# A change to a kernel

A Trainium2 kernel in Tile for eight cores. Each change is traced through the code before it is run; then its result is given, and at the end why.

## The inputs

From the reference program:

~~~python
kernel_name = 'mk_perceiver_d1_seqx_r4_427319'
~~~

The reference program's inputs, by name, type and shape, before any split over the cores:

~~~text
x: bfloat16 [16, 64, 256]
ctx_1024: bfloat16 [16, 1601, 256]
L0_xattn_Wq: bfloat16 [256, 1024]
L0_xattn_Wkv: bfloat16 [256, 2048]
L0_xattn_Wo: bfloat16 [1024, 256]
L0_xattn_ln_g: bfloat16 [256]
L0_xattn_ln_b: bfloat16 [256]
L0_attn_q_heads: bfloat16 [256, 256]
L0_attn_k_heads: bfloat16 [256, 256]
L0_attn_v_heads: bfloat16 [256, 256]
L0_attn_output_proj: bfloat16 [256, 256]
L0_ffn_Wgate: bfloat16 [256, 8]
L0_ffn_bgate: bfloat16 [8]
L0_ffn_W1: bfloat16 [8, 256, 512]
L0_ffn_b1: bfloat16 [8, 512]
L0_ffn_W2: bfloat16 [8, 256, 512]
L0_ffn_b2: bfloat16 [8, 512]
L0_ffn_Wg: bfloat16 [8, 512, 512]
L0_ffn_bg: bfloat16 [8, 512]
L0_ffn_Wl: bfloat16 [8, 512, 512]
L0_ffn_bl: bfloat16 [8, 512]
L0_ffn_W3: bfloat16 [8, 512, 256]
L0_ffn_b3: bfloat16 [8, 256]
~~~

## The kernel

This version passes the check below.

~~~python
import concourse.bass as bass
from contextlib import contextmanager
import concourse.tile as tile
from concourse import mybir
FP32 = mybir.dt.float32
BF16 = mybir.dt.bfloat16
I32 = mybir.dt.int32
ALU = mybir.AluOpType
ACTF = mybir.ActivationFunctionType
RANKS = [list(range(8))]
ALL = ("core_a", "core_b", "hbm")
def input_shard_spec():
    e3 = (ALL, None, None)
    e2 = (ALL, None)
    return {
        "x": e3,
        "ctx_1024": e3,
        "L0_ffn_W1": e3,
        "L0_ffn_W2": e3,
        "L0_ffn_Wg": e3,
        "L0_ffn_Wl": e3,
        "L0_ffn_W3": e3,
        "L0_ffn_b1": e2,
        "L0_ffn_b2": e2,
        "L0_ffn_bg": e2,
        "L0_ffn_bl": e2,
        "L0_ffn_b3": e2,
    }
def kernel(tc, ins, outs):
    nc = tc.nc
    out = outs[0]
    LOOK = 2
    DEN = 1e30
    NK, NT, TAIL, TPAD, EPS = 1601, 13, 65, 80, 1e-5
    with (
        tc.sbuf_pool(name="const", bufs=1) as cp,
        tc.sbuf_pool(name="big", bufs=1) as bp,
        tc.sbuf_pool(name="work", bufs=2) as wp,
        tc.sbuf_pool(name="att", bufs=5) as ap_,
        tc.psum_pool(name="ps_s", bufs=3) as pss,
        tc.psum_pool(name="ps_acc", bufs=1) as psa,
        tc.psum_pool(name="ps_t", bufs=3) as pst,
    ):
        def ps(name):
            return pss.tile([128, 512], FP32, name=name, tag="s")
        def pt(name, dt=FP32):
            return pst.tile([128, 512 if dt == FP32 else 1024], dt, name=name, tag="t")
        zz = cp.tile([128, 512], BF16, name="zz")
        onesc = cp.tile([128, 1], BF16, name="onesc")
        tiny = cp.tile([1, 8], FP32, name="tiny")
        nc.vector.memset(tiny[:], 0.0)
        nc.scalar.activation(tiny[:, 4:8], tiny[:, 0:4], ACTF.Exp)
        nc.vector.memset(zz[:], 0.0)
        xf = cp.tile([128, 256], BF16, name="xf")
        wkv = bp.tile([128, 2, 2048], BF16, name="wkv")
        wq = bp.tile([128, 2, 1024], BF16, name="wq")
        gb = cp.tile([128, 2, 2], BF16, name="gb")
        wkv_d = ins["L0_xattn_Wkv"].rearrange("(h p) n -> p h n", p=128)
        wq_d = ins["L0_xattn_Wq"].rearrange("(h p) n -> p h n", p=128)
        ctx_sb = [bp.tile([128, NT, 256], BF16, name=f"ctx{b}") for b in range(2)]
        xh = [bp.tile([128, NT, 256], BF16, name=f"xh{b}") for b in range(2)]
        xhT = [bp.tile([128, NT, 2, 128], BF16, name=f"xhT{b}") for b in range(2)]
        ctx_d = [ins["ctx_1024"][b, 0:1536, :].rearrange("(p k) d -> p k d", p=128) for b in range(2)]
        def ctx_load(eng, b, k0, k1):
            if k0 < 12:
                eng.dma_start(out=ctx_sb[b][:, k0:min(k1, 12), :], in_=ctx_d[b][:, k0:min(k1, 12), :])
            if k1 == NT:
                eng.dma_start(out=ctx_sb[b][0:TAIL, 12, :], in_=ins["ctx_1024"][b, 1536:NK, :])
        wo = bp.tile([128, 8, 256], BF16, name="wo")
        WA = ("q_heads", "k_heads", "v_heads", "output_proj")
        wa = bp.tile([128, 4, 2, 256], BF16, name="wa")
        waA = bp.tile([128, 4, 2, 2, 128], BF16, name="waA")
        w1 = bp.tile([128, 2, 512], BF16, name="w1")
        w2 = bp.tile([128, 2, 512], BF16, name="w2")
        wg = bp.tile([128, 4, 512], BF16, name="wg")
        wl = bp.tile([128, 4, 512], BF16, name="wl")
        w3 = bp.tile([128, 4, 256], BF16, name="w3")
        fb = cp.tile([128, 4, 4], BF16, name="fb")
        wg9 = cp.tile([128, 2, 9], BF16, name="wg9")
        bg9 = cp.tile([128, 9], BF16, name="bg9")
        b3 = cp.tile([1, 2, 256], BF16, name="b3")
        with tc.manual_schedule(engines={mybir.EngineType.SP}):
            nc.sync.dma_start(out=xf[:], in_=ins["x"].rearrange("b s d -> (b s) d"))
            nc.sync.dma_start(out=wkv[:, :, 0:512], in_=wkv_d[:, :, 0:512])
            ctx_load(nc.sync, 0, 0, 2)
            nc.sync.dma_start(out=wq[:, :, 0:512], in_=wq_d[:, :, 0:512])
            ctx_load(nc.sync, 0, 2, 4)
            nc.sync.dma_start(out=wkv[:, :, 512:1024], in_=wkv_d[:, :, 512:1024])
            nc.sync.dma_start(out=wq[:, :, 512:1024], in_=wq_d[:, :, 512:1024])
            ctx_load(nc.sync, 0, 4, 8)
            nc.sync.dma_start(out=gb[:, 1, :], in_=ins["L0_xattn_ln_b"].rearrange("(h p) -> p h", p=128))
            ctx_load(nc.sync, 0, 8, 13)
            nc.sync.dma_start(out=wkv[:, :, 1024:2048], in_=wkv_d[:, :, 1024:2048])
            ctx_load(nc.sync, 1, 0, 6)
            ctx_load(nc.sync, 1, 6, 13)
            nc.sync.dma_start(out=wo[:], in_=ins["L0_xattn_Wo"].rearrange("(t p) n -> p t n", p=128))
        nc.scalar.dma_start(out=gb[:, 0, :], in_=ins["L0_xattn_ln_g"].rearrange("(h p) -> p h", p=128))
        ident = cp.tile([128, 128], BF16, name="ident")
        mm = cp.tile([128, 2, 256], BF16, name="mm")
        tk = cp.tile([128, 2, 256], BF16, name="tk")
        tv = cp.tile([128, 2, 256], BF16, name="tv")
        cmask = cp.tile([128, 64], BF16, name="cmask")
        cmask8 = cp.tile([128, 8, 64], BF16, name="cmask8")
        keep = cp.tile([128, 8, 64], BF16, name="keep")
        hmask = cp.tile([128, 8, 64], BF16, name="hmask")
        cst = [cp.tile([128, NT, 6], FP32, name=f"cst{b}") for b in range(2)]
        cmv = [cp.tile([128, NT, 2], FP32, name=f"cmv{b}") for b in range(2)]
        crs = [cp.tile([128, NT], FP32, name=f"crs{b}") for b in range(2)]
        gbf = cp.tile([128, 2], FP32, name="gbf")
        mhalf = cp.tile([128, 8], FP32, name="mhalf")
        def warm(n):
            wt = ps("warm")
            for _ in range(n):
                nc.tensor.matmul(wt[:], lhsT=zz[:, 0:128], rhs=zz[:], start=True, stop=True)
        warm(6)
        def rsqrt_ops(dst, var, p, n, tag):
            v = wp.tile([128, n], FP32, name="rv" + tag)
            if tag == "l":
                V = nc.vector
                y = wp.tile([128, n], FP32, name="ry" + tag)
                t = wp.tile([128, n], FP32, name="rt" + tag)
                u = wp.tile([128, n], FP32, name="ru" + tag)
                V.tensor_scalar(out=v[p], in0=var, scalar1=EPS, scalar2=None, op0=ALU.add)
                V.tensor_scalar(out=y[p].bitcast(I32), in0=v[p].bitcast(I32), scalar1=-0.5, scalar2=float(0x5F3759DF), op0=ALU.mult, op1=ALU.add)
                V.scalar_tensor_tensor(out=t[p], in0=y[p], scalar=y[p], in1=v[p], op0=ALU.mult, op1=ALU.mult)
                V.tensor_scalar(out=u[p], in0=t[p], scalar1=0.375, scalar2=-1.25, op0=ALU.mult, op1=ALU.add)
                V.tensor_tensor(out=u[p], in0=u[p], in1=t[p], op=ALU.mult)
                yield V.scalar_tensor_tensor(out=dst, in0=u[p], scalar=1.875, in1=y[p], op0=ALU.add, op1=ALU.mult)
                return
            yield nc.gpsimd.tensor_scalar(out=v[p], in0=var, scalar1=EPS, scalar2=None, op0=ALU.add)
            yield nc.gpsimd.tensor_tensor(out=dst, in0=v[p], in1=mhalf[p, 0:n], op=ALU.pow)
        def layernorm(dst, src, p, tag):
            st = wp.tile([128, 6], FP32, name="st" + tag)
            mv = wp.tile([128, 2], FP32, name="mv" + tag)
            rs = wp.tile([128, 1], FP32, name="rs" + tag)
            nc.vector.bn_stats(st[p], src)
            nc.vector.bn_aggr(mv[p], st[p])
            for _ in rsqrt_ops(rs[p], mv[p, 1:2], p, 1, "l"):
                pass
            nc.vector.tensor_scalar(out=dst, in0=src, scalar1=mv[p, 0:1], scalar2=rs[p], op0=ALU.subtract, op1=ALU.mult)
        def transposes(dst, src, p, nblk, eng):
            n = p.stop - p.start
            t_ = pt("ptr", BF16)
            for i in range(nblk):
                nc.tensor.transpose(t_[:, i * n:(i + 1) * n], src[:, i * 128:(i + 1) * 128], ident[p, p])
            eng(dst, t_[:, 0:nblk * n].rearrange("p (i n) -> p i n", i=nblk))
        full = slice(0, 128)
        xn = cp.tile([128, 256], BF16, name="xn")
        xnT = cp.tile([128, 2, 128], BF16, name="xnT")
        qT = cp.tile([128, 2, 8, 64], BF16, name="qT")
        wkT = cp.tile([128, 8, 256], BF16, name="wkT")
        QT = bp.tile([128, 2, 2, 16, 64], BF16, name="QT")
        def wkT_part(j):
            pw = pt("pw")
            for t in range(2):
                for hd in range(2):
                    nc.tensor.matmul(pw[:, t * 256:(t + 1) * 256], lhsT=wkv[:, hd, (2 * j + t) * 128:(2 * j + t + 1) * 128],
                                     rhs=tk[:, hd, :], start=(hd == 0), stop=(hd == 1))
            nc.scalar.copy(wkT[:, 2 * j:2 * j + 2, :], pw[:].rearrange("p (t n) -> p t n", t=2))
        def q_part(b, g, eng=None):
            pq = pt("pq")
            for t in range(4):
                for hd in range(2):
                    nc.tensor.matmul(pq[:, t * 64:(t + 1) * 64], lhsT=wq[:, hd, (4 * g + t) * 128:(4 * g + t + 1) * 128],
                                     rhs=xnT[:, hd, 64 * b:64 * b + 64], start=(hd == 0), stop=(hd == 1))
            dst, src = qT[:, b, 4 * g:4 * g + 4, :], pq[:, 0:256].rearrange("p (t n) -> p t n", t=4)
            if eng:
                eng.tensor_scalar(out=dst, in0=src, scalar1=0.125, scalar2=None, op0=ALU.mult)
            else:
                nc.scalar.activation(dst, src, ACTF.Copy, scale=0.125)
        def q_both():
            pq = pt("pq")
            for t in range(4):
                for hd in range(2):
                    nc.tensor.matmul(pq[:, t * 128:(t + 1) * 128], lhsT=wq[:, hd, (4 + t) * 128:(5 + t) * 128],
                                     rhs=xnT[:, hd, :], start=(hd == 0), stop=(hd == 1))
            for b in range(2):
                nc.scalar.activation(qT[:, b, 4:8, :], pq[:].rearrange("p (t c n) -> p c t n", t=4, c=2)[:, b], ACTF.Copy, scale=0.125)
        def Q_both(par, half):
            pQ = ps("pQ")
            o = 64 * par
            for i in range(4):
                nc.tensor.matmul(pQ[:, i * 128:(i + 1) * 128], lhsT=wkT[o:o + 64, 4 + i, half * 128:half * 128 + 128],
                                 rhs=qT[o:o + 64, :, 4 + i, :], start=True, stop=True)
            for b in range(2):
                dst = QT[:, half, b, 8:16, :].rearrange("p (t two) q -> p two t q", two=2)[:, par]
                nc.scalar.copy(dst, pQ[:].rearrange("p (t c q) -> p c t q", t=4, c=2)[:, b])
        def Q_part(b, g, odd=None):
            for par in range(2):
                pQ = ps("pQ")
                o = 64 * par
                for half in range(2):
                    for i in range(4):
                        nc.tensor.matmul(pQ[:, half * 256 + i * 64:half * 256 + (i + 1) * 64],
                                         lhsT=wkT[o:o + 64, 4 * g + i, half * 128:half * 128 + 128],
                                         rhs=qT[o:o + 64, b, 4 * g + i, :], start=True, stop=True)
                dst = QT[:, :, b, 8 * g:8 * g + 8, :].rearrange("p f (t two) q -> p f two t q", two=2)[:, :, par]
                (odd if odd and par else nc.scalar.copy)(dst, pQ[:].rearrange("p (f t q) -> p f t q", f=2, t=4))
        def stats_ops(b, k0, k1):
            for k in range(k0, k1):
                np_ = 128 if k < 12 else TAIL
                yield nc.vector.bn_stats(cst[b][0:np_, k, :], ctx_sb[b][0:np_, k, :])
            for k in range(k0, k1):
                np_ = 128 if k < 12 else TAIL
                yield nc.vector.bn_aggr(cmv[b][0:np_, k, :], cst[b][0:np_, k, :])
        def chain_ops(b, k0, k1):
            return rsqrt_ops(crs[b][:, k0:k1], cmv[b][:, k0:k1, 1], full, k1 - k0, f"c{k1 - k0}")
        def apply(b, k0, k1):
            for k in range(k0, k1):
                np_ = 128 if k < 12 else TAIL
                nc.vector.tensor_scalar(out=xh[b][0:np_, k, 0:255], in0=ctx_sb[b][0:np_, k, 0:255],
                                        scalar1=cmv[b][0:np_, k, 0:1], scalar2=crs[b][0:np_, k:k + 1],
                                        op0=ALU.subtract, op1=ALU.mult)
        def pe_T(b, k0, k1):
            t_ = pt("ptx", BF16)
            for k in range(k0, k1):
                np_ = 128 if k < 12 else TPAD
                for hd in range(2):
                    c = ((k - k0) * 2 + hd) * 128
                    nc.tensor.transpose(t_[:, c:c + np_], xh[b][0:np_, k, hd * 128:(hd + 1) * 128], ident[0:np_, 0:np_])
            def copy():
                kf = min(k1, 12)
                last = nc.vector.tensor_copy(xhT[b][:, k0:kf, :, :].rearrange("p k h r -> p (k h r)"), t_[:, 0:(kf - k0) * 256])
                if k1 == NT:
                    last = nc.vector.tensor_copy(xhT[b][:, 12, :, 0:TPAD], t_[:, (12 - k0) * 256:(13 - k0) * 256].rearrange("p (h r) -> p h r", h=2)[:, :, 0:TPAD])
                return last
            return copy
        def dma_T(b, k0, k1):
            kf = min(k1, 12)
            nc.sync.dma_start_transpose(
                out=xhT[b][:, k0:kf, :, :].rearrange("p k h r -> p (k h) r"),
                in_=xh[b][:, k0:kf, :].rearrange("p k d -> p (k d)"))
            if k1 == NT:
                nc.sync.dma_start_transpose(out=xhT[b][:, 12, :, 0:TPAD], in_=xh[b][0:TPAD, 12, :])
        done = object()
        def run(*gens):
            gens = list(gens)
            while gens:
                for g in list(gens):
                    if next(g, done) is done:
                        gens.remove(g)
        outT = bp.tile([128, 8, 128], BF16, name="outT")
        UNITS = [(0, 0), (0, 1), (1, 0), (1, 1)]
        OTs = {}
        rcs = cp.tile([128, 32], FP32, name="rcs")
        STEPS = [(u, kt) for u in range(4) for kt in range(NT)]
        ENGS = (mybir.EngineType.PE, mybir.EngineType.Activation, mybir.EngineType.DVE, mybir.EngineType.Pool, mybir.EngineType.SP)
        ats, accs = {}, {}
        bad = cp.tile([1, 1], I32, name="bad")
        def rows(kt):
            return 128 if kt < 12 else TAIL
        def x_scores(i):
            u, kt = STEPS[i]
            b, hh = UNITS[u]
            sp = ps("sp")
            for half in range(2):
                nc.tensor.matmul(sp[0:rows(kt), :], lhsT=xhT[b][:, kt, half, 0:rows(kt)],
                                 rhs=QT[:, half, b, hh * 8:hh * 8 + 8, :].rearrange("p h q -> p (h q)"), start=(half == 0), stop=(half == 1))
            return sp
        def x_exp(i, at):
            m = rows(STEPS[i][1])
            nc.scalar.activation(at[0:m, :], x_scores(i)[0:m, :], ACTF.Exp)
        def x_acc():
            return [psa.tile([128, 512], FP32, name=f"acc{i_}", tag=f"acc{i_}") for i_ in range(2)]
        def x_pv(i, at, acc):
            u, kt = STEPS[i]
            m = rows(kt)
            for half in range(2):
                nc.tensor.matmul(acc[half][:], lhsT=xh[UNITS[u][0]][0:m, kt, half * 128:(half + 1) * 128], rhs=at[0:m, :],
                                 start=(kt == 0), stop=(kt == NT - 1))
        def x_out(acc, OT):
            nc.vector.tensor_copy(OT[0][:], acc[0][:])
            nc.scalar.copy(OT[1][:], acc[1][:])
        def x_max():
            for u in range(4):
                b, hh = UNITS[u]
                mx = wp.tile([128, 512], FP32, name="mx")
                for kt in range(NT):
                    m = rows(kt)
                    sp = x_scores(u * NT + kt)
                    if kt == 0:
                        nc.vector.tensor_copy(mx[:], sp[:])
                    else:
                        nc.vector.tensor_tensor(out=mx[0:m, :], in0=mx[0:m, :], in1=sp[0:m, :], op=ALU.max)
                mrow = wp.tile([1, 512], FP32, name="mrow")
                nc.gpsimd.tensor_reduce(out=mrow[:], in_=mx[:], axis=mybir.AxisListType.C, op=ALU.max)
                nrow = wp.tile([1, 512], BF16, name="nrow")
                nc.vector.tensor_scalar(out=nrow[:], in0=mrow[:], scalar1=-1.0, scalar2=None, op0=ALU.mult)
                nc.gpsimd.dma_start(out=QT[127:128, 1, b, hh * 8:hh * 8 + 8, :].rearrange("p h q -> p (h q)"), in_=nrow[:])
        def main_x(safe=False):
            ops = []
            for i in range(len(STEPS) + LOOK):
                if i < len(STEPS):
                    ops.append((0, i))
                ops.append((1, i - LOOK) if i >= LOOK else None)
            ops = [o for o in ops if o]
            for n in reversed(range(len(ops) - 1)):
                if ops[n][0] == 1 and ops[n][1] > 0 and STEPS[ops[n][1]][1] == 0:
                    ops[n], ops[n + 1] = ops[n + 1], ops[n]
            for kind, i in ops:
                u, kt = STEPS[i]
                if kind == 0:
                    ats[i] = ap_.tile([128, 512], BF16, name="at")
                    x_exp(i, ats[i])
                else:
                    if kt == 0:
                        accs[u] = x_acc()
                    x_pv(i, ats[i], accs[u])
                    if kt == NT - 1:
                        OTs[u] = [wp.tile([128, 512], BF16, name=f"OT{i_}") for i_ in range(2)]
                        x_out(accs[u], OTs[u])
                        start(evac_tail(u, safe), 3)
                yield
        bg = []
        defer = []
        def start(gen, wait=0):
            bg.append([gen, wait])
        def tick():
            for t in list(bg):
                t[1] -= 1
                if t[1] <= 0:
                    w = next(t[0], done)
                    if w is done:
                        bg.remove(t)
                    else:
                        t[1] = w
        def drive(main, n=None):
            while n is None or n > 0:
                late_ops = defer[:]
                defer.clear()
                fin_ = next(main, done) is done
                if not fin_:
                    tick()
                for f in late_ops:
                    f()
                if fin_:
                    return
                if n is not None:
                    n -= 1
        def flush():
            while bg:
                tick()
        def po_mm(u, g, OT):
            b, hh = UNITS[u]
            r = slice(64 * b, 64 * b + 64)
            po = pt("po")
            for i in range(4):
                h = hh * 8 + g * 4 + i
                for half in range(2):
                    nc.tensor.matmul(po[r, i * 65:(i + 1) * 65], lhsT=OT[half][:, (g * 4 + i) * 64:(g * 4 + i + 1) * 64],
                                     rhs=wv2[:, half, h, :], start=(half == 0), stop=(half == 1))
            po3 = po[r, 0:260].rearrange("p (h e) -> p h e", e=65)
            rc = rcs[:, hh * 8 + g * 4:hh * 8 + g * 4 + 4]
            nc.vector.reciprocal(rc[r].unsqueeze(2), po3[:, :, 64:65])
            otm = wp.tile([128, 4, 64], BF16, name="otm")
            nc.vector.tensor_tensor(out=otm[r], in0=po3[:, :, 0:64], in1=rc[r].unsqueeze(2).to_broadcast([64, 4, 64]), op=ALU.mult)
            return otm
        def po_T(u, g, otm):
            b, hh = UNITS[u]
            r = slice(64 * b, 64 * b + 64)
            t0 = hh * 4 + g * 2
            transposes(outT[:, t0:t0 + 2, r], otm[r].rearrange("p h e -> p (h e)"), r, 2, nc.vector.tensor_copy)
        def evac_tail(u, safe):
            b, hh = UNITS[u]
            r = slice(64 * b, 64 * b + 64)
            m0 = po_mm(u, 0, OTs[u])
            m1 = po_mm(u, 1, OTs[u])
            if hh == 1:
                py = pt("py")
                for t in range(4):
                    nc.tensor.matmul(py[r, 0:256], lhsT=outT[:, t, r], rhs=wo[:, t, :], start=(t == 0), stop=False)
            yield 3
            po_T(u, 0, m0)
            po_T(u, 1, m1)
            yield 2
            if hh == 1:
                yield from tail(b, py, safe)
        wv2 = bp.tile([128, 2, 16, 65], BF16, name="wv2")
        def wv2_pv(jt, n):
            pv = pt("pv")
            for hd in range(2):
                nc.tensor.matmul(pv[:], lhsT=tv[:, hd, jt * 128:(jt + 1) * 128],
                                 rhs=wkv[:, hd, 1024 + n * 512:1024 + (n + 1) * 512], start=(hd == 0), stop=(hd == 1))
            nc.scalar.copy(wv2[:, jt, 8 * n:8 * n + 8, 0:64], pv[:].rearrange("p (h e) -> p h e", e=64))
        CH = [(0, 1), (1, 2), (2, 3), (3, 4), (4, 6), (6, 8), (8, 10), (10, 13)]
        with tc.manual_schedule(engines={mybir.EngineType.Pool, mybir.EngineType.DVE, mybir.EngineType.PE, mybir.EngineType.Activation}):
            nc.gpsimd.memset(mhalf[:], -0.5)
            nc.gpsimd.memset(ident[:], 1.0)
            nc.gpsimd.affine_select(out=ident[:], in_=ident[:], compare_op=ALU.is_equal, fill=0.0,
                                    base=0, pattern=[[-1, 128]], channel_multiplier=1)
            nc.gpsimd.memset(mm[:, 1, 0:128], 0.0)
            nc.vector.memset(mm[:, 0, 128:256], 0.0)
            nc.vector.tensor_copy(mm[:, 0, 0:128], ident[:])
            nc.vector.tensor_copy(mm[:, 1, 128:256], ident[:])
            nc.gpsimd.affine_select(out=mm[:, 1, :], in_=mm[:, 1, :], compare_op=ALU.not_equal, fill=-1.0,
                                    base=-127, pattern=[[0, 256]], channel_multiplier=1)
            nc.vector.memset(mm[:, :, 255:256], 0.0)
            nc.scalar.copy(gbf[:], gb[:, 0, :])
            for hd in range(2):
                nc.scalar.activation(tk[:, hd, :], mm[:, hd, :], ACTF.Copy, scale=gbf[:, hd:hd + 1])
            for b in range(2):
                nc.gpsimd.memset(xh[b][64:96, 12, :], 0.0)
                nc.gpsimd.memset(xh[b][:, :, 255:256], 1.0)
                nc.gpsimd.memset(cmv[b][:, 12, :], 1.0)
            layernorm(xn[:], xf[:], full, "x")
            wkT_part(0)
            run(stats_ops(0, *CH[0]))
            run(chain_ops(0, *CH[0]))
            transposes(xnT[:], xn[:], full, 2, nc.vector.tensor_copy)
            wkT_part(1)
            st1 = stats_ops(0, *CH[1])
            next(st1)
            q_part(0, 0, nc.vector)
            warm(1)
            run(st1)
            run(chain_ops(0, *CH[1]))
            apply(0, *CH[0])
            Q_part(0, 0)
            pend = pe_T(0, *CH[0])
            wkT_part(2)
            q_both()
            main = main_x()
            def prep0():
                nc.gpsimd.tensor_copy(tv[:], tk[:])
                nc.gpsimd.tensor_copy(tv[:, :, 255:256], gb[:, 1, :].unsqueeze(2))
                nc.gpsimd.memset(wv2[:, :, :, 64:65], 0.0)
                nc.gpsimd.affine_select(out=wv2[:, 1, :, 64:65], in_=wv2[:, 1, :, 64:65], compare_op=ALU.not_equal, fill=1.0,
                                        base=-127, pattern=[[0, 16], [0, 1]], channel_multiplier=1)
                for par in range(2):
                    for half in range(2):
                        Q_both(par, half)
                        yield 2
                for n in range(2):
                    for jt in range(2):
                        wv2_pv(jt, n)
                        yield 2
            def slots(c):
                return sum(2 if k >= LOOK else 1 for k in range(*c))
            for i, c in enumerate(CH):
                if i == 0:
                    continue
                if i + 1 < len(CH):
                    run(stats_ops(0, *CH[i + 1]))
                    run(chain_ops(0, *CH[i + 1]))
                pend()
                apply(0, *c)
                if i == 5:
                    start(prep0(), 4)
                n = slots(CH[i - 1])
                if i == 3:
                    wkT_part(3)
                first = 0 if i < 4 else n // 2
                drive(main, first)
                if c[0] >= 10:
                    dma_T(0, *c)
                    pend = lambda: None
                else:
                    pend = pe_T(0, *c)
                drive(main, n - first)
            pend()
            for i, nm in enumerate(WA):
                nc.sync.dma_start(out=wa[:, i], in_=ins["L0_attn_" + nm].rearrange("(h p) n -> p h n", p=128))
            for t_, nm in ((w1, "W1"), (w2, "W2"), (wg, "Wg"), (wl, "Wl"), (w3, "W3")):
                nc.sync.dma_start(out=t_[:], in_=ins["L0_ffn_" + nm][0].rearrange("(h p) n -> p h n", p=128))
            waT = {nm: waA[:, i] for i, nm in enumerate(WA)}
            fbf = cp.tile([128, 4, 4], FP32, name="fbf")
            hbg = cp.tile([128, 4], FP32, name="hbg")
            ones1 = cp.tile([1, 128], BF16, name="ones1")
            def ln1():
                for c in ((0, 6), (6, 13)):
                    for k in range(*c):
                        np_ = 128 if k < 12 else TAIL
                        nc.vector.bn_stats(cst[1][0:np_, k, :], ctx_sb[1][0:np_, k, :])
                        nc.vector.bn_aggr(cmv[1][0:np_, k, :], cst[1][0:np_, k, :])
                        yield 1
                    run(chain_ops(1, *c))
                    yield 4
                    for k in range(c[0], c[1]):
                        apply(1, k, k + 1)
                        if k % 2:
                            yield 1
                    dma_T(1, *c)
                nc.sync.dma_start_transpose(out=waA[:].rearrange("p m o i r -> p (m o i) r"), in_=wa[:].rearrange("p m o n -> p (m o n)"))
            def prep1():
                nc.gpsimd.memset(onesc[:], 1.0)
                q_part(1, 0)
                yield 2
                Q_part(1, 0)
                yield 2
                nc.gpsimd.memset(cmask[:], 0.0)
                for b in range(2):
                    r = slice(64 * b, 64 * b + 64)
                    nc.gpsimd.affine_select(out=cmask[r, :], in_=cmask[r, :], compare_op=ALU.is_ge, fill=-30000.0,
                                            base=0, pattern=[[1, 64]], channel_multiplier=-1)
                nc.gpsimd.tensor_copy(cmask8[:], cmask[:].unsqueeze(1).to_broadcast([128, 8, 64]))
                nc.gpsimd.memset(keep[:], 1.0)
                for b in range(2):
                    r = slice(64 * b, 64 * b + 64)
                    nc.gpsimd.affine_select(out=keep[r], in_=keep[r], compare_op=ALU.is_ge, fill=0.0,
                                            base=0, pattern=[[0, 8], [1, 64]], channel_multiplier=-1)
                nc.gpsimd.memset(hmask[:], 1.0)
                nc.gpsimd.affine_select(out=hmask[:], in_=hmask[:], compare_op=ALU.is_ge, fill=0.0,
                                        base=0, pattern=[[-16, 8], [0, 64]], channel_multiplier=1)
                nc.gpsimd.affine_select(out=hmask[:], in_=hmask[:], compare_op=ALU.is_ge, fill=0.0,
                                        base=15, pattern=[[16, 8], [0, 64]], channel_multiplier=-1)
                for i, nm in enumerate(("b1", "b2", "bg", "bl")):
                    nc.gpsimd.dma_start(out=fb[:, i, :], in_=ins["L0_ffn_" + nm][0].rearrange("(h p) -> p h", p=128))
                nc.gpsimd.dma_start(out=wg9[:, :, 0:8], in_=ins["L0_ffn_Wgate"].rearrange("(h p) n -> p h n", p=128))
                nc.gpsimd.dma_start(out=bg9[:, 0:8], in_=ins["L0_ffn_bgate"].rearrange("(o e) -> o e", o=1).to_broadcast([128, 8]))
                nc.gpsimd.dma_start(out=b3[:], in_=ins["L0_ffn_b3"][0:1, :].unsqueeze(1).to_broadcast([1, 2, 256]))
                pid = nc.gpsimd.partition_id()
                nc.gpsimd.dma_start(out=wg9[:, :, 8:9], in_=ins["L0_ffn_Wgate"][:, bass.ds(pid, 1)].rearrange("(h p) n -> p h n", p=128))
                nc.gpsimd.dma_start(out=bg9[:, 8:9], in_=ins["L0_ffn_bgate"][bass.ds(pid, 1)].rearrange("(o e) -> o e", o=1).to_broadcast([128, 1]))
                nc.gpsimd.memset(ones1[:], 2.0)
                nc.gpsimd.tensor_copy(fbf[:], fb[:])
                nc.gpsimd.tensor_scalar(out=hbg[:], in0=fbf[:, 2, :], scalar1=0.5, scalar2=None, op0=ALU.mult)
            x1 = cp.tile([128, 256], FP32, name="x1")
            x2 = cp.tile([128, 256], FP32, name="x2")
            xn1 = cp.tile([128, 256], BF16, name="xn1")
            xn2 = cp.tile([128, 256], BF16, name="xn2")
            va = cp.tile([128, 16, 17], BF16, name="va")
            nc.gpsimd.memset(va[:, :, 16:17], 1.0)
            sa = cp.tile([128, 16, 64], BF16, name="sa")
            rca = rcs[:, 16:32]
            oa = cp.tile([128, 16, 16], BF16, name="oa")
            XW = [128, 132]
            xn2T = [cp.tile([128, XW[b]], BF16, name=f"xn2T{b}") for b in range(2)]
            xall = [bp.tile([128, 8, XW[b]], BF16, name=f"xall{b}") for b in range(2)]
            nc.gpsimd.memset(xn2T[1][:, 128:132], 0.0)
            okt = cp.tile([128, 32], FP32, name="okt")
            def tail(b, py, safe):
                r = slice(64 * b, 64 * b + 64)
                for t in range(4, 8):
                    nc.tensor.matmul(py[r, 0:256], lhsT=outT[:, t, r], rhs=wo[:, t, :], start=False, stop=(t == 7))
                nc.vector.tensor_tensor(out=x1[r], in0=py[r, 0:256], in1=xf[r], op=ALU.add)
                layernorm(xn1[r], x1[r], r, "a")
                yield 6 - b
                xn1T = wp.tile([128, 2, 64], BF16, name="xn1T")
                transposes(xn1T[:], xn1[r], r, 2, nc.vector.tensor_copy)
                yield 1
                pqk = pt("pqk")
                for i, nm in enumerate(("q_heads", "k_heads")):
                    for oh in range(2):
                        c = (i * 2 + oh) * 64
                        for ih in range(2):
                            nc.tensor.matmul(pqk[:, c:c + 64], lhsT=waT[nm][:, oh, ih, :],
                                             rhs=xn1T[:, ih, :], start=(ih == 0), stop=(ih == 1))
                qk = wp.tile([128, 4, 64], BF16, name="qk")
                nc.vector.tensor_copy(qk[:, 0:2], pqk[:, 0:128].rearrange("p (c n) -> p c n", n=64))
                nc.scalar.copy(qk[:, 2:4], pqk[:, 128:256].rearrange("p (c n) -> p c n", n=64))
                qbs = []
                for oh in range(2):
                    qb = wp.tile([128, 8, 64], BF16, name="qb")
                    nc.vector.tensor_tensor(out=qb[:], in0=qk[:, oh, :].unsqueeze(1).to_broadcast([128, 8, 64]), in1=hmask[:], op=ALU.mult)
                    qbs.append(qb)
                pvv = pt("pvv")
                for ih in range(2):
                    nc.tensor.matmul(pvv[r, 0:256], lhsT=xn1T[:, ih, :], rhs=waT["v_heads"][:, :, ih, :], start=(ih == 0), stop=(ih == 1))
                nc.scalar.copy(va[r, :, 0:16], pvv[r, 0:256].rearrange("p (h d) -> p h d", d=16))
                yield 2
                for oh in range(2):
                    def scores(last=True):
                        psc = pt("psc")
                        if safe:
                            nc.tensor.matmul(psc[r, :], lhsT=ident[r, r], rhs=cmask8[r].rearrange("p h q -> p (h q)"), start=True, stop=False)
                        nc.tensor.matmul(psc[r, :], lhsT=qk[:, 2 + oh, :], rhs=qbs[oh][:].rearrange("p h q -> p (h q)"), start=not safe, stop=last)
                        return psc
                    if safe:
                        sc = wp.tile([128, 512], FP32, name="mx")
                        nc.vector.memset(sc[:], -1e30)
                        nc.vector.tensor_copy(sc[r], scores()[r, :])
                        mrow = wp.tile([1, 512], FP32, name="mrow")
                        nc.gpsimd.tensor_reduce(out=mrow[:], in_=sc[:], axis=mybir.AxisListType.C, op=ALU.max)
                        nrow = wp.tile([1, 512], BF16, name="nrow")
                        nc.vector.tensor_scalar(out=nrow[:], in0=mrow[:], scalar1=-0.5, scalar2=None, op0=ALU.mult)
                        psc = scores(False)
                        nc.tensor.matmul(psc[r, :], lhsT=ones1[:, 0:64], rhs=nrow[:], start=False, stop=True)
                    else:
                        psc = scores()
                    nc.scalar.activation(sa[r, oh * 8:oh * 8 + 8, :], psc[r, :].rearrange("p (h q) -> p h q", q=64), ACTF.Exp, scale=0.25)
                    if not safe:
                        nc.vector.tensor_tensor(out=sa[r, oh * 8:oh * 8 + 8, :], in0=sa[r, oh * 8:oh * 8 + 8, :], in1=keep[r], op=ALU.mult)
                yield 2
                pav = pt("pav")
                for h in range(16):
                    nc.tensor.matmul(pav[r, h * 17:(h + 1) * 17], lhsT=sa[r, h, :], rhs=va[r, h, :], start=True, stop=True)
                    if h == 7:
                        yield 1
                pav3 = pav[r, 0:272].rearrange("p (h d) -> p h d", d=17)
                nc.vector.reciprocal(rca[r].unsqueeze(2), pav3[:, :, 16:17])
                nc.vector.tensor_tensor(out=oa[r], in0=pav3[:, :, 0:16], in1=rca[r].unsqueeze(2).to_broadcast([64, 16, 16]), op=ALU.mult)
                nc.vector.tensor_scalar(out=okt[r], in0=rcs[r], scalar1=1.0 / DEN, scalar2=None, op0=ALU.is_ge)
                nc.vector.scalar_tensor_tensor(out=okt[r], in0=rcs[r], scalar=DEN, in1=okt[r], op0=ALU.is_le, op1=ALU.mult)
                nc.vector.tensor_reduce(out=xn2T[1][r, 128:129], in_=okt[r], axis=mybir.AxisListType.X, op=ALU.min)
                yield 2
                oaT = wp.tile([128, 2, 64], BF16, name="oaT")
                transposes(oaT[:], oa[r].rearrange("p h d -> p (h d)"), r, 2, nc.vector.tensor_copy)
                yield 1
                pp = pt("pp")
                for ih in range(2):
                    nc.tensor.matmul(pp[r, 0:256], lhsT=oaT[:, ih, :], rhs=waT["output_proj"][:, :, ih, :], start=(ih == 0), stop=(ih == 1))
                nc.vector.tensor_tensor(out=x2[r], in0=pp[r, 0:256], in1=x1[r], op=ALU.add)
                layernorm(xn2[r], x2[r], r, "f")
                yield 6 - b
                transposes(xn2T[b][:, 0:128].rearrange("p (h f) -> p h f", h=2), xn2[r], r, 2, nc.vector.tensor_copy)
                with tc.collective(replica_groups=RANKS, shared_outs=[xall[b][:]], sems=1) as cc:
                    (recv,) = cc.sems
                    inc = cc.remote_dma_broadcast_einops(xall[b][:], xn2T[b][:], remote_sem=recv, repeat="R p f -> S p R f")
                    cc.wait_inc(recv, inc, acquire=[xall[b][:]])
                yield 1
            wown = [cp.tile([128, 4], FP32, name=f"wown{b}") for b in range(2)]
            ysend = [bp.tile([128, 4, 256], BF16, name=f"ysend{b}") for b in range(2)]
            red = cp.tile([128, 256], BF16, name="red")
            def xcols(b, ih):
                return xall[b][:, :, ih * 64:ih * 64 + 64].rearrange("p s (i j) -> p i s j", j=16)
            def gate(b):
                xcc = wp.tile([128, 2, 4, 128], BF16, name="xcc")
                for ih in range(2):
                    nc.gpsimd.tensor_copy(xcc[:, ih].rearrange("p i (s j) -> p i s j", j=16), xcols(b, ih))
                yield 8 if b else 10
                pg = pt("pg")
                for i in range(4):
                    for ih in range(2):
                        nc.tensor.matmul(pg[:, i * 9:(i + 1) * 9], lhsT=xcc[:, ih, i, :], rhs=wg9[:, ih, :], start=(ih == 0), stop=(ih == 1))
                if b == 1:
                    nc.tensor.matmul(pg[0:1, 64:72], lhsT=onesc[:], rhs=xall[1][:, :, 128], start=True, stop=True)
                gt = wp.tile([128, 4, 9], FP32, name="gt")
                nc.vector.tensor_tensor(out=gt[:], in0=pg[:, 0:36].rearrange("p (i e) -> p i e", e=9),
                                        in1=bg9[:].unsqueeze(1).to_broadcast([128, 4, 9]), op=ALU.add)
                if b == 1:
                    okc = cp.tile([1, 1], FP32, name="okc")
                    nc.vector.tensor_reduce(out=okc[:], in_=pg[0:1, 64:72], axis=mybir.AxisListType.X, op=ALU.min)
                    nc.vector.tensor_scalar(out=bad[:], in0=okc[:], scalar1=127.5, scalar2=None, op0=ALU.is_lt)
                g8 = wp.tile([128, 4, 8], FP32, name="g8")
                for i in range(4):
                    nc.vector.max(g8[:, i, :], gt[:, i, 0:8])
                dd = wp.tile([128, 2, 4], FP32, name="dd")
                nc.gpsimd.tensor_tensor(out=dd[:, 0, :], in0=gt[:, :, 8], in1=g8[:, :, 0], op=ALU.subtract)
                nc.gpsimd.tensor_tensor(out=dd[:, 1, :], in0=g8[:, :, 1], in1=g8[:, :, 0], op=ALU.subtract)
                yield 4
                ge = wp.tile([128, 2, 4], FP32, name="ge")
                nc.scalar.activation(ge[:], dd[:], ACTF.Exp)
                sel = wp.tile([128, 4], FP32, name="sel")
                nc.vector.tensor_tensor(out=sel[:], in0=gt[:, :, 8], in1=g8[:, :, 1], op=ALU.is_ge)
                nc.gpsimd.tensor_tensor(out=sel[:], in0=sel[:], in1=ge[:, 0, :], op=ALU.mult)
                gs = wp.tile([128, 4], FP32, name="gs")
                nc.gpsimd.tensor_scalar(out=gs[:], in0=ge[:, 1, :], scalar1=2.0, scalar2=2.0, op0=ALU.mult, op1=ALU.add)
                yield 4
                gr = wp.tile([128, 4], FP32, name="gr")
                nc.vector.reciprocal(gr[:], gs[:])
                nc.gpsimd.tensor_tensor(out=wown[b][:], in0=sel[:], in1=gr[:], op=ALU.mult)
            def ffn(b, spare_dve):
                xc = [xcols(b, ih) for ih in range(2)]
                z = wp.tile([128, 4, 512], BF16, name="z")
                o = wp.tile([128, 4, 512], BF16, name="o")
                def y_start(pool):
                    py = [pool("pyy"), pool("pyy")]
                    for p_ in py:
                        nc.tensor.matmul(p_[:], lhsT=ones1[:], rhs=b3[:].rearrange("p i n -> p (i n)"), start=True, stop=False)
                    return py
                if not spare_dve:
                    py = y_start(pt)
                def pair(n):
                    if n % 2:
                        pa, pb = (psa.tile([128, 512], FP32, name=f"facc{i_}", tag=f"acc{i_}") for i_ in range(2))
                    else:
                        pa, pb = ps("pa"), ps("pb")
                    return pa[:], pb[:]
                for ft in range(4):
                    fs = slice(ft * 128, (ft + 1) * 128)
                    pa, pb = pair(ft)
                    for ih in range(2):
                        nc.tensor.matmul(pa, lhsT=w1[:, ih, fs], rhs=xc[ih], start=(ih == 0), stop=(ih == 1))
                    ta = wp.tile([128, 512], BF16, name="ta")
                    nc.scalar.activation(ta[:], pa, ACTF.Identity, bias=fbf[:, 0, ft:ft + 1])
                    yield
                    for ih in range(2):
                        nc.tensor.matmul(pb, lhsT=w2[:, ih, fs], rhs=xc[ih], start=(ih == 0), stop=(ih == 1))
                    if spare_dve:
                        tb = wp.tile([128, 512], BF16, name="tb")
                        nc.scalar.activation(tb[:], pb, ACTF.Identity, bias=fbf[:, 1, ft:ft + 1])
                        nc.gpsimd.tensor_tensor(out=z[:, ft, :], in0=ta[:], in1=tb[:], op=ALU.mult)
                    else:
                        nc.vector.scalar_tensor_tensor(out=z[:, ft, :], in0=pb, scalar=fbf[:, 1, ft:ft + 1], in1=ta[:], op0=ALU.add, op1=ALU.mult)
                    yield
                prs, gps = {}, {}
                def after_a(ft):
                    th = wp.tile([128, 512], BF16, name="th")
                    gg = wp.tile([128, 512], BF16, name="gg")
                    gp = gps[ft] = wp.tile([128, 512], BF16, name=f"gp{ft % 3}")
                    pa = prs[ft][0]
                    nc.scalar.activation(th[:], pa, ACTF.Tanh, bias=hbg[:, ft:ft + 1], scale=0.5)
                    nc.scalar.activation(gg[:], pa, ACTF.Identity, bias=fbf[:, 2, ft:ft + 1])
                    later(ft, lambda: nc.vector.scalar_tensor_tensor(out=gp[:], in0=th[:], scalar=1.0, in1=gg[:], op0=ALU.add, op1=ALU.mult))
                def after_b(ft):
                    pb = prs[ft][1]
                    if spare_dve:
                        lb = wp.tile([128, 512], BF16, name="lb")
                        nc.scalar.activation(lb[:], pb, ACTF.Identity, bias=fbf[:, 3, ft:ft + 1])
                        later(ft, lambda: nc.gpsimd.tensor_tensor(out=o[:, ft, :], in0=gps[ft][:], in1=lb[:], op=ALU.mult))
                    else:
                        for c in ([slice(0, 256), slice(256, 512)] if ft == 3 else [slice(0, 512)]):
                            nc.vector.scalar_tensor_tensor(out=o[:, ft, c], in0=pb[:, c], scalar=fbf[:, 3, ft:ft + 1], in1=gps[ft][:, c], op0=ALU.add, op1=ALU.mult)
                        if ft == 2:
                            held.pop()()
                held = []
                def later(ft, f):
                    if spare_dve:
                        defer.append(f)
                    elif ft == 3:
                        held.append(f)
                    else:
                        f()
                seq = [(w_, 0, k) for k in range(4) for w_ in range(2)]
                for w_, ft in ((0, 1), (1, 1), (0, 2), (0, 3), (1, 2), (1, 3)):
                    seq += [(w_, ft, k) for k in range(4)]
                for j, (w_, ft, k) in enumerate(seq):
                    if ft not in prs:
                        prs[ft] = pair(ft)
                    nc.tensor.matmul(prs[ft][w_], lhsT=(wg, wl)[w_][:, k, ft * 128:(ft + 1) * 128], rhs=z[:, k, :], start=(k == 0), stop=(k == 3))
                    if k == 3:
                        (after_a, after_b)[w_](ft)
                    if j % 2:
                        yield
                def y_mm(i, k):
                    dst = py[i // 2][:, (i % 2) * 256:(i % 2) * 256 + 256]
                    nc.tensor.matmul(dst, lhsT=o[:, k, i * 128:(i + 1) * 128], rhs=w3[:, k, :], start=False, stop=(k == 3 and i % 2 == 1))
                if spare_dve:
                    py = y_start(ps)
                if spare_dve:
                    for i in range(4):
                        for k in range(2):
                            y_mm(i, k)
                        if i < 3:
                            yield
                else:
                    for k in range(3):
                        for i in range(4):
                            y_mm(i, k)
                if spare_dve:
                    for i in range(4):
                        y_mm(i, 2)
                yield
                for i in range(4):
                    y_mm(i, 3)
                for i in range(4):
                    src = py[i // 2][:, (i % 2) * 256:(i % 2) * 256 + 256]
                    if spare_dve or i in (2, 3):
                        nc.scalar.activation(ysend[b][:, i, :], src, ACTF.Copy, scale=wown[b][:, i:i + 1])
                    else:
                        nc.vector.tensor_scalar(out=ysend[b][:, i, :], in0=src, scalar1=wown[b][:, i:i + 1], scalar2=None, op0=ALU.mult)
                r = slice(64 * b, 64 * b + 64)
                with tc.collective(replica_groups=RANKS, shared_outs=[red[r]], shared_ins=[ysend[b][:]], sems=1) as cc:
                    (recv,) = cc.sems
                    inc = cc.remote_dma_broadcast_einops(red[r], ysend[b][:], remote_sem=recv, reduce="R (S j) i f -> S (i j) f", op=ALU.add)
                    cc.wait_inc(recv, inc, acquire=[red[r]])
                yield
            fin = cp.tile([128, 256], BF16, name="fin")
            oall = bp.tile([128, 8, 256], BF16, name="oall")
            outv = out.rearrange("(r b) s d -> b s r d", b=2)
            def finish(b):
                r = slice(64 * b, 64 * b + 64)
                nc.vector.tensor_tensor(out=fin[r], in0=red[r], in1=x2[r], op=ALU.add)
                with tc.collective(replica_groups=RANKS, shared_outs=[oall[r]], sems=1) as cc:
                    (recv,) = cc.sems
                    inc = cc.remote_dma_broadcast_einops(oall[r], fin[r], remote_sem=recv, repeat="R p f -> S p R f")
                    cc.wait_inc(recv, inc, acquire=[oall[r]])
                nc.sync.dma_start(out=outv[b], in_=oall[r])
                yield 1
            start(ln1())
            drive(main, 2 * (CH[-1][1] - CH[-1][0]))
            start(prep1())
            drive(main, 2 * 46 - LOOK - 2 * CH[-1][1])
            start(gate(0))
            drive(main)
            drive(ffn(0, True))
            flush()
            start(finish(0), 16)
            start(gate(1), 2)
            drive(ffn(1, False))
            flush()
            redo = nc.values_load(bad[0:1, 0:1], engines=ENGS, min_val=0, max_val=1)
            run(finish(1))
            with tc.If(redo != 0, preferred_fallthrough_block=False):
                x_max()
                drive(main_x(True))
                flush()
                for b in range(2):
                    run(gate(b))
                    drive(ffn(b, b == 0))
                    flush()
                    run(finish(b))
~~~

## The check

Each version is built for the chip and then run in the instruction-level simulator with its race detector on. The run must end, and the outputs must be finite and agree with the reference within bounds. A version can fail by a data race, a semaphore race, a deadlock, NaN or inf, wrong values, a read of memory that it has not written, or a refusal by the build. The simulator fills memory that was never written with NaN and refuses most reads of bytes that still belong to an earlier tile. Tile gives a tile its slot at its first write; tiles of one tag take their slots in the order in which the code first writes them, while other ready work may be reordered; a deadlock over slots is found when the kernel is built.

## Change 1, to the kernel above

~~~diff
--- before.py
+++ after.py
@@ -372,7 +372,7 @@
             yield 3
             po_T(u, 0, m0)
             po_T(u, 1, m1)
-            yield 2
+            yield 2 - b
             if hh == 1:
                 yield from tail(b, py, safe)
         wv2 = bp.tile([128, 2, 16, 65], BF16, name="wv2")
@@ -451,11 +451,7 @@
                     wkT_part(3)
                 first = 0 if i < 4 else n // 2
                 drive(main, first)
-                if c[0] >= 10:
-                    dma_T(0, *c)
-                    pend = lambda: None
-                else:
-                    pend = pe_T(0, *c)
+                pend = pe_T(0, *c)
                 drive(main, n - first)
             pend()
             for i, nm in enumerate(WA):
@@ -602,7 +598,7 @@
                 nc.vector.tensor_tensor(out=x2[r], in0=pp[r, 0:256], in1=x1[r], op=ALU.add)
                 layernorm(xn2[r], x2[r], r, "f")
                 yield 6 - b
-                transposes(xn2T[b][:, 0:128].rearrange("p (h f) -> p h f", h=2), xn2[r], r, 2, nc.vector.tensor_copy)
+                transposes(xn2T[b][:, 0:128].rearrange("p (h f) -> p h f", h=2), xn2[r], r, 2, nc.scalar.copy)
                 with tc.collective(replica_groups=RANKS, shared_outs=[xall[b][:]], sems=1) as cc:
                     (recv,) = cc.sems
                     inc = cc.remote_dma_broadcast_einops(xall[b][:], xn2T[b][:], remote_sem=recv, repeat="R p f -> S p R f")
@@ -683,36 +679,39 @@
                     else:
                         nc.vector.scalar_tensor_tensor(out=z[:, ft, :], in0=pb, scalar=fbf[:, 1, ft:ft + 1], in1=ta[:], op0=ALU.add, op1=ALU.mult)
                     yield
-                prs, gps = {}, {}
+                prs, gps, held = {}, {}, []
+                def run_now(f):
+                    f()
                 def after_a(ft):
                     th = wp.tile([128, 512], BF16, name="th")
                     gg = wp.tile([128, 512], BF16, name="gg")
                     gp = gps[ft] = wp.tile([128, 512], BF16, name=f"gp{ft % 3}")
                     pa = prs[ft][0]
-                    nc.scalar.activation(th[:], pa, ACTF.Tanh, bias=hbg[:, ft:ft + 1], scale=0.5)
-                    nc.scalar.activation(gg[:], pa, ACTF.Identity, bias=fbf[:, 2, ft:ft + 1])
-                    later(ft, lambda: nc.vector.scalar_tensor_tensor(out=gp[:], in0=th[:], scalar=1.0, in1=gg[:], op0=ALU.add, op1=ALU.mult))
+                    def acts():
+                        nc.scalar.activation(th[:], pa, ACTF.Tanh, bias=hbg[:, ft:ft + 1], scale=0.5)
+                        nc.scalar.activation(gg[:], pa, ACTF.Identity, bias=fbf[:, 2, ft:ft + 1])
+                    def prod():
+                        nc.vector.scalar_tensor_tensor(out=gp[:], in0=th[:], scalar=1.0, in1=gg[:], op0=ALU.add, op1=ALU.mult)
+                    if spare_dve:
+                        defer.append(lambda: (acts(), defer.append(prod)))
+                    else:
+                        acts()
+                        (held.append if ft == 3 else run_now)(prod)
                 def after_b(ft):
                     pb = prs[ft][1]
                     if spare_dve:
                         lb = wp.tile([128, 512], BF16, name="lb")
                         nc.scalar.activation(lb[:], pb, ACTF.Identity, bias=fbf[:, 3, ft:ft + 1])
-                        later(ft, lambda: nc.gpsimd.tensor_tensor(out=o[:, ft, :], in0=gps[ft][:], in1=lb[:], op=ALU.mult))
+                        op = lambda: nc.gpsimd.tensor_tensor(out=o[:, ft, :], in0=gps[ft][:], in1=lb[:], op=ALU.mult)
+                        defer.append(lambda: defer.append(op))
                     else:
                         for c in ([slice(0, 256), slice(256, 512)] if ft == 3 else [slice(0, 512)]):
                             nc.vector.scalar_tensor_tensor(out=o[:, ft, c], in0=pb[:, c], scalar=fbf[:, 3, ft:ft + 1], in1=gps[ft][:, c], op0=ALU.add, op1=ALU.mult)
                         if ft == 2:
                             held.pop()()
-                held = []
-                def later(ft, f):
-                    if spare_dve:
-                        defer.append(f)
-                    elif ft == 3:
-                        held.append(f)
-                    else:
-                        f()
-                seq = [(w_, 0, k) for k in range(4) for w_ in range(2)]
-                for w_, ft in ((0, 1), (1, 1), (0, 2), (0, 3), (1, 2), (1, 3)):
+                seq = [(w_, 0, k) for k in range(3) for w_ in range(2)] + [(0, 1, k) for k in range(3)]
+                seq += [(0, 0, 3), (1, 0, 3), (0, 1, 3)]
+                for w_, ft in ((1, 1), (0, 2), (0, 3), (1, 2), (1, 3)):
                     seq += [(w_, ft, k) for k in range(4)]
                 for j, (w_, ft, k) in enumerate(seq):
                     if ft not in prs:
~~~

### Trace

1. Hunks in order.
 - `yield 2 - b` in `evac_tail`: units with b = 1 resume one tick sooner. It moves the traced order of unit 3's tail and touches tag `t`.
 - CH[7] = (10, 13) now takes `pe_T` instead of `dma_T`: PE transposes into a tag `t` tile, DVE copies into `xhT[0]`.
 - The `xn2T` evacuation moves from `nc.vector.tensor_copy` to `nc.scalar.copy`.
 - `ffn`: `acts`/`prod`/`op` are deferred one drive step further for b = 0, `held` moves up, `seq` is reordered. Touched: tags `s`, `acc0`, `acc1`, `th`, `gg`, `gp*`, `lb`, buffers `z`, `o`.

2. Hunk 1. For b = 1 the value is 1, never 0. `tick` sets `t[1] = w`, decrements it next tick and resumes. Unit 2 has hh = 0, so its generator merely ends sooner. For unit 3, the last `x_pv` calls `start(evac_tail(3), 3)` and the same drive step ticks it to 2. In `ffn(0)` ticks, the first segment runs at 2, `po_T` at 5, `tail` at 6 (formerly 7). The later yields 5, 1, 2, 2, 1, 2, 1, 5 give 11, 12, 14, 16, 17, 19, 20, 25. The xall[1] collective is therefore traced at tick 25. `ffn(0)` makes 8 + 16 + 3 + 1 + 1 = 29 yields, so its own collective still comes afterwards, and every core traces the same order.

3. Does the shift overfill tag `t` (3 slots)? Tiles held across yields are `py` (tick 2 to 6) and `pav` (over one yield). `pg` of `gate(0)` is read before its next yield. `ffn(0, True)` takes its `py` pair from `ps`, tag `s`. So one held tile plus short ones whose readers are traced before the next first write. Every release precedes the reuse in traced order, and no cycle forms.

4. Hunk 2, bounds. `pt("ptx", BF16)` is [128, 1024] bf16, 2048 bytes, one bank. For k0 = 10, `c` is 0, 128, 256, 384 for k = 10, 11 and 512, 640 for k = 12 with width 80; the last column is 719. The copy takes columns 0:512 for k = 10, 11, all written. For k = 12 it takes 512:768 viewed as (h r), then `[:, :, 0:TPAD]`: 512..591 and 640..719, exactly the written ones. The Trainium skill's PSUM page says a 2-byte PE transpose writes pairs as whole words; widths 128 and 80 are even and every start is even, so each element lands at its own address.

5. Are rows 65..79 of `xh[0][:, 12]` written before the transpose reads 0:80? `nc.gpsimd.memset(xh[b][64:96, 12, :], 0.0)` covers them, column 255 gets 1.0, and `apply` fills rows 0..64, columns 0..254. The identity is `ident[0:80, 0:80]`, matching. All operands have writers.

6. Is `xhT[0]` k = 10..12 read before `pend()` writes it? By i = 7 the main generator has advanced slots(0..8) = 2 + 12 = 14 steps; the two drives of 2 make 18, which is scores 0..9 and PV 0..7. The final `pend()` after the loop is traced before the next `drive(main`, so score 10 follows the copy. PV 10 reads `xh`, not `xhT`.

7. The ptx tile is now held across `drive(main, 2)`. `prep0` started at i = 5 with wait 4, so it acts at ticks 4, 6, 8, 10 (`Q_both`, tag `s`) and 12 (`wv2_pv`, tag `t`). Ticks 11 and 12 fall in this window, so one `pv` joins one ptx: two of three slots. No engine waits on something behind it. The dropped `dma_T` leaves no hand-written wait behind; the remaining transposes all sit on SP.

8. Hunk 3. `eng(dst, t_...)` becomes `nc.scalar.copy(dst, src)`: source bf16 PSUM, destination bf16 SBUF. The PSUM page allows ScalarE to read any dtype at element alignment. Shape [128, 2, 64] on both sides. Column 128 of `xn2T[1]` stays with DVE's `tensor_reduce` and the Pool memset, disjoint from 0:128. The collective now depends on ACT as well; the accesses are tile-tracked, so the semaphore is generated.

9. Hunk 4, `seq`. j = 0..5 are ft 0, k 0..2, both weights; 6..8 are (0,1,0..2); 9 is (0,0,3); 10 is (1,0,3); 11 is (0,1,3); 12..15 are (1,1); 16..19 are (0,2); 20..23 are (0,3); 24..27 are (1,2); 28..31 are (1,3). Every (w, ft) gets k = 0..3 once, in order, with start at k = 0 and stop at k = 3. Could two open groups share a bank? `pair` gives each group its own [128, 512] FP32 tile, a full bank, so three open groups do not clear each other's bits.

10. Deferred order, b = 0, with step n covering j = 2n, 2n+1. `drive` copies `defer` before `next(main)`, so an item queued in step s runs at the end of s+1. `after_a` falls at steps 4, 5, 9, 11, so `acts` run at 5, 6, 10, 12 and `prod` at 6, 7, 11, 13. `after_b` falls at 5, 7, 13, 15, so `op` runs at 7, 9, 15, 17. Each `op(ft)` follows `prod(ft)`; the tightest is ft 0, 6 then 7.

11. Is `o` written before `y_mm` reads it? Step 16 does `y_start` and k = 0, 1 for i = 0; steps 17, 18, 19 do the other i, and step 19 ends with k = 2; step 20 does k = 3. Writers: o[0] at 7, o[1] at 9, o[2] at 15, o[3] at 17. All precede, and `defer` is empty long before `drive` returns.

12. Slots with the longer life of `pa`. acc0 of ft 1 is read by `acts` at step 6; ft 3 first writes acc0 at j = 20, step 10. acc1 of ft 1 is read by `lb` at 7, rewritten at j = 28, step 14. Earlier, j = 6 rewrites acc0 of the w1 pass, whose `ta` read is already traced. Tag `s`: pa(0), pb(0) are read at step 5, ft 2 starts at step 8; y_start at 16 follows reads of pa(2) at 10 and pb(2) at 13. `th`/`gg` first writes at 5, 6, 10, 12 have reads at 6, 7, 11, 13; `lb` writes at 5, 7, 13, 15 have reads at 7, 9, 15, 17. Two buffers suffice.

13. b = 1. `acts()` run at once, `prod` too except ft 3, which `held` keeps from j = 23 to the pop in `after_b(2)` at j = 27; `after_b(3)` at j = 31 then reads gps[3]. `gps[0]` is ready at j = 9 for j = 10. Closures `th`, `gg`, `gp`, `pa`, `lb`, `ft` are locals of each call, so no late rebinding.

14. Weighing. No fault was met. The riskiest new access is `op(0)` reading `gps[0]`, one step after its writer; the double deferral `defer.append(lambda: defer.append(op))` closes it. Next is the 80-row transpose, closed by the memset of rows 64:96. The forecast is that the version should pass.

Verdict before the run: it passes the check (chance of passing: 93 in 100).

### Result

The version passed the check.

## Why change 1 passed

A near version read memory that it had not written, or went out of bounds:

~~~text
concourse.bass_interp.WorkerFailure: Worker process crashed during simulation: 1 (exit code 1), 2 (exit code 1), 3 (exit code 1), 4 (exit code 1), 5 (exit code 1), 6 (exit code 1), 7 (exit code 1), 8 (exit code 1)
Worker 1 raised RuntimeError: Attempt to read data for sbuf tensor gp0_1377 (id: 213) accessed memory that's uninitialized
(The other workers' errors are in this exception's `raised`, and on stderr.)
~~~

From that version to this one:

~~~diff
--- before.py
+++ after.py
@@ -703,5 +703,6 @@
                         lb = wp.tile([128, 512], BF16, name="lb")
                         nc.scalar.activation(lb[:], pb, ACTF.Identity, bias=fbf[:, 3, ft:ft + 1])
-                        defer.append(lambda: nc.gpsimd.tensor_tensor(out=o[:, ft, :], in0=gps[ft][:], in1=lb[:], op=ALU.mult))
+                        op = lambda: nc.gpsimd.tensor_tensor(out=o[:, ft, :], in0=gps[ft][:], in1=lb[:], op=ALU.mult)
+                        defer.append(lambda: defer.append(op))
                     else:
                         for c in ([slice(0, 256), slice(256, 512)] if ft == 3 else [slice(0, 512)]):
~~~

The easiest place to break is the product of feed-forward tile ft 0 in `ffn(0, True)`. `drive` copies `late_ops = defer[:]` before `next(main, done)` and calls the copied items after it, so an item queued in one step runs at the end of the next.

`after_a(0)` comes at j = 9, step 4. `acts` therefore runs at the end of step 5 and only then queues `prod`, which runs in step 6.

`after_b(0)` comes at j = 10, step 5, inside `next(main, done)`, so it queues its item ahead of `prod`. Queued once, the multiply would run in step 6 before `prod` and read `gps[0]` unwritten. The near version has exactly that line, and its message names `gp0_1377` as uninitialized. The tile meant is that of ft 0: the name also fits ft 3, but there `prod` runs at 13 and a single deferral at 16, so the writer comes first.

Here `defer.append(lambda: defer.append(op))` moves the multiply to step 7, after `prod` at 6. The other pairs run at 7 then 9, 11 then 15, and 13 then 17. Tile orders a read after the writes traced before it, and a write traced later cannot feed it.

The 80-row transpose holds because `nc.gpsimd.memset(xh[b][64:96, 12, :], 0.0)` covers rows 65 to 79.

The trace in hindsight. The forecast was right. Step 10 decided it: it put `prod` of ft 0 at step 6 and its `op` at 7, calling that pair the tightest, and step 14 named the double deferral as the line that closes it. The near version's failure on gp0 bears that out. Step 3 closed the slot question for tag `t` by a general count rather than tile by tile; the build's success settles that no slot deadlock arises. The run also settles the 80-row identity transpose and the ScalarE evacuation of `xn2T` in the simulator; on a chip both are not run.

To carry over. When a change splits deferred work into a chain that queues its next part as it runs, work out for each producer and consumer the drive step and the position in the queue: a consumer queued once can be traced ahead of a producer queued from inside a deferred call.
